# A change to a kernel

A Trainium2 kernel in Tile. Each change is traced through the code before it is run; then its result is given, and at the end why.

## The inputs

The reference program's inputs, by name, type and shape:

~~~text
x: float32 [32, 128, 128]
ctx_1024: float32 [32, 128, 128]
mask_BxS2_bf1: bool [32, 128]
mask_BxS_ik0: int32 [32, 128]
L0_xattn_Wq: float32 [128, 128]
L0_xattn_bq: float32 [128]
L0_xattn_Wk: float32 [128, 128]
L0_xattn_bk: float32 [128]
L0_xattn_Wv: float32 [128, 128]
L0_xattn_bv: float32 [128]
L0_xattn_Wo: float32 [128, 128]
L0_xattn_bo: float32 [128]
L0_ffn_w_gate: float32 [128, 8]
L0_ffn_w1: float32 [8, 128, 512]
L0_ffn_w2: float32 [8, 512, 128]
L1_xattn_Wq: float32 [128, 1024]
L1_xattn_Wkv: float32 [128, 2048]
L1_xattn_Wout: float32 [1024, 128]
L1_xattn_bout: float32 [128]
L1_ffn_w1: float32 [128, 512]
L1_ffn_b1: float32 [512]
L1_ffn_w2: float32 [512, 128]
L1_ffn_b2: float32 [128]
~~~

## The kernel

This version passes the check below. Parts that the changes do not touch are left out, as marked.

~~~python
import math
from contextlib import ExitStack
import concourse.bass as bass
import concourse.tile as tile
from concourse import mybir
from concourse.masks import make_identity
from concourse._compat import with_exitstack
F16 = mybir.dt.float16
F32 = mybir.dt.float32
I32 = mybir.dt.int32
U8 = mybir.dt.uint8
AF = mybir.ActivationFunctionType
ALU = mybir.AluOpType
AX = mybir.AxisListType
PSUM = bass.MemoryType.PSUM
DRAM = bass.MemoryType.DRAM
@with_exitstack
def xattn_moe_kernel(
    ctx: ExitStack,
    tc: tile.TileContext,
    x, ctxT, mask0, mask1,
    wq0, wk0, wv0, wo0, bq0, bk0, bv0, bo0,
# ... lines 23 to 26 left out
):
    nc = tc.nc
    B, S, D = 32, 128, 128
    T = B * S
    NT = T // 128
    H = 16
    G = T // 512
    E = 8
    WS = 256.0
    IWS = 1.0 / WS
    R8 = 1.0 / math.sqrt(8.0)
    LN256 = math.log(256.0)
    TS = 256
    TJ = TS // 128
    NTILE = (2 * T + E * (TS - 1)) // TS
    REG = T + TS
    NSPARE = NTILE - 2 * T // TS
    NROW = E * REG + NSPARE * TS
    NBW = 4
    const = ctx.enter_context(tc.tile_pool(name="const", bufs=1))
    mp = ctx.enter_context(tc.tile_pool(name="mp", bufs=2))
    mapp = ctx.enter_context(tc.tile_pool(name="mapp", bufs=1))
    drp = ctx.enter_context(tc.tile_pool(name="drp", bufs=1, space=DRAM))
    pools = {}
    def open_psum(stack, **banks):
        for k, n in banks.items():
            pools[k] = stack.enter_context(tc.tile_pool(name=f"ps_{k}", bufs=n, space=PSUM))
    def bank(kind, shape, name, dt=F32):
        return pools[kind].tile(shape, dt, tag=kind, name=name)
    xs = const.tile([128, NT, 128], F32, name="xs")
    xf = x.rearrange("b s d -> (b s) d").rearrange("(t p) d -> p t d", p=128)
    of = out.rearrange("b s d -> (b s) d").rearrange("(t p) d -> p t d", p=128)
    def load_x(g):
        nc.sync.dma_start(xs[:, 4 * g : 4 * g + 4, :], xf[:, 4 * g : 4 * g + 4, :])
    ident = const.tile([128, 128], F32, name="ident")
    make_identity(nc, ident)
    identh = const.tile([128, 128], F16, name="identh")
    nc.vector.tensor_copy(identh, ident)
    ones2 = const.tile([2, 512], F16, name="ones2")
    nc.gpsimd.memset(ones2, 1.0)
    mhalf = const.tile([128, 4], F32, name="mhalf")
    nc.gpsimd.memset(mhalf, -0.5)
    def load_split(pool, stage, src, shape, name):
        hi = pool.tile(shape, F16, name=f"{name}_hi")
        lo = pool.tile(shape, F16, name=f"{name}_lo")
# ... lines 72 to 79 left out
        for c in range(0, n, step):
            st = stage.tile([shape[0], step], F32, tag="stage", name=f"st_{name}_{c}")
# ... lines 82 to 87 left out
    def load_bias_rows(pool, stage, src, n, name, scale):
        rows = pool.tile([2, n], F16, name=f"{name}_rows")
        st = stage.tile([1, 512], F32, tag="bst", name=f"bst_{name}", bufs=1)
        nc.sync.dma_start(st[:, :n], src)
        lo = stage.tile([1, 512], F16, tag="blo", name=f"blo_{name}", bufs=1)
        nc.scalar.activation(rows[0:1, :], st[:, :n], AF.Copy, scale=scale)
        nc.vector.scalar_tensor_tensor(
            lo[:, :n], st[:, :n], scale, rows[0:1, :], ALU.mult, ALU.subtract
        )
        nc.sync.dma_start(rows[1:2, :], lo[:, :n])
        return rows
    def mm3(o, a, b, first=True, last=True):
        ah, al = a
        bh, bl = b
        nc.tensor.matmul(o, ah, bl, start=first, stop=False)
        nc.tensor.matmul(o, ah, bh, start=False, stop=False)
        nc.tensor.matmul(o, al, bh, start=False, stop=last)
    def split(hi, lo, src, scale=1.0):
        nc.scalar.activation(hi, src, AF.Copy, scale=scale)
        if scale == 1.0:
            nc.vector.tensor_tensor(lo, src, hi, ALU.subtract)
        else:
            nc.vector.scalar_tensor_tensor(lo, src, scale, hi, ALU.mult, ALU.subtract)
    def layer_norm(t0, n, name, st, on_act):
        def stats(j):
            def f():
                if j == 0:
                    st["mv"] = pools["ln"].tile([128, n, 2], F32, tag=f"mv{n}", name=f"mv_{name}_{t0}")
                b6 = pools["ln"].tile([128, 6], F32, tag="bst6", name=f"bs_{name}_{t0}_{j}")
                nc.vector.bn_stats(b6, xs[:, t0 + j, :])
                nc.vector.bn_aggr(st["mv"][:, j, :], b6)
            return f
        def root():
            mv = st["mv"]
            rstd = pools["ln"].tile([128, n], F32, tag=f"rstd{n}", name=f"rs_{name}_{t0}")
            nc.vector.tensor_scalar(rstd, mv[:, :, 1], 1e-5, None, ALU.add)
            nc.gpsimd.tensor_tensor(rstd, rstd, mhalf[:, :n], ALU.pow)
            st["rstd"] = rstd
            if on_act:
                nb = pools["ln"].tile([128, n], F32, tag=f"nb{n}", name=f"nb_{name}_{t0}")
                nc.vector.scalar_tensor_tensor(nb, mv[:, :, 0], -1.0, rstd, ALU.mult, ALU.mult)
                st["nb"] = nb
        def norm(j):
            def f():
                if j == 0:
                    st["xn"] = pools["ln"].tile([128, n, 128], F32, tag=f"xn{n}{name}", name=f"xn_{name}_{t0}")
                xn, src = st["xn"][:, j, :], xs[:, t0 + j, :]
                if on_act:
                    nc.scalar.activation(
                        xn, src, AF.Identity, bias=st["nb"][:, j : j + 1], scale=st["rstd"][:, j : j + 1]
                    )
                else:
                    nc.gpsimd.tensor_scalar(
                        xn, src, st["mv"][:, j, 0:1], st["rstd"][:, j : j + 1], ALU.subtract, ALU.mult
                    )
            return f
        return [stats(j) for j in range(n)], root, [norm(j) for j in range(n)]
    def transpose_split(t0, n, name, xn):
        w = 128 * n
        p = bank("mm", [128, 512], f"lnps_{name}_{t0}")
        for j in range(n):
            nc.tensor.transpose(p[:, 128 * j : 128 * j + 128], xn[:, j, :], ident)
        hi = pools["ln"].tile([128, w], F16, tag=f"xnh{n}", name=f"xnh_{name}_{t0}")
        lo = pools["ln"].tile([128, w], F16, tag=f"xnl{n}", name=f"xnl_{name}_{t0}")
        split(hi, lo, p[:, :w])
        return hi, lo
    def col(p, j, w=128):
        return p[0][:, w * j : w * j + w], p[1][:, w * j : w * j + w]
    class Plan:
        def __init__(self):
            self.items = []
        def at(self, pos, *fns, step=0.0):
            for i, fn in enumerate(fns):
                self.items.append((pos + step * i, len(self.items), fn))
        def run(self, until=None):
            self.items.sort(key=lambda e: e[:2])
            while self.items and (until is None or self.items[0][0] < until):
                self.items.pop(0)[2]()
    xd = drp.tile([NROW, 128], F32, name="xd")
    yd = drp.tile([NTILE * TS, 128], F32, name="yd")
    wd = drp.tile([E * 128, 2048], F16, name="wd")
    posi = const.tile([128, G, 2, 4], I32, name="posi")
    posf = const.tile([128, G, 2, 4], F32, name="posf")
    ypos = const.tile([128, G, 2, 4], I32, name="ypos")
    gate = const.tile([128, G, 2, 4], F32, name="gate")
    iot = const.tile([128, E], F32, name="iot")
    eoff = const.tile([128, E], F32, name="eoff")
    bcur = const.tile([128, E], F32, name="bcur")
    ltri = const.tile([128, 128], F16, name="ltri")
    onesq = const.tile([128, 128], F16, name="onesq")
    zrow = const.tile([128, 128], F32, name="zrow")
    def free_order(ins, key):
        tc.declare_no_dep(ins.ins, group=key, reason="rows of distinct slots")
        tc.add_to_no_dep_group(key, ins.ins)
    def route_init():
        nc.gpsimd.iota(iot, [[-1, E]], base=E, channel_multiplier=0, allow_small_or_imprecise_dtypes=True)
        nc.gpsimd.iota(eoff, [[REG, E]], base=0, channel_multiplier=0, allow_small_or_imprecise_dtypes=True)
        nc.gpsimd.tensor_copy(bcur, eoff)
        nc.gpsimd.memset(ltri, 1.0)
        nc.gpsimd.affine_select(
            out=ltri, in_=ltri, pattern=[[1, 128]], compare_op=ALU.is_gt, fill=0.0, base=0, channel_multiplier=-1
        )
        nc.gpsimd.memset(onesq, 1.0)
        nc.gpsimd.memset(zrow, 0.0)
        free_order(
            nc.sync.dma_start(
                xd[E * REG :, :].rearrange("(a p) d -> p a d", p=128),
                zrow.unsqueeze(1).to_broadcast([128, NSPARE * TJ, 128]),
            ), "xd"
        )
    def tl(shape, dt, nm):
        return mapp.tile(shape, dt, tag=nm, name=nm)
    KM = T // TS
    ktile = tl([128, E, KM], F32, "ktile")
    upper = tl([128, E, E], F32, "upper")
    tio = tl([128, NTILE], F32, "tio")
    tsl = tl([128, NTILE], F32, "tsl")
    sh = [128, 4, E]
    def bc(t):
        return t.unsqueeze(2).to_broadcast(sh)
    def route(g):
        st = {}
        stats, root, norms = layer_norm(4 * g, 4, "moe", st, True)
        def u_tr():
            st["xt"] = transpose_split(4 * g, 4, "moe", st["xn"])
        def u_logit():
            psl = bank("mm", [128, 4, E], f"psl_{g}")
            for j in range(4):
                mm3(psl[:, j, :], col(st["xt"], j), Wg)
            lg = mp.tile(sh, F32, tag="lg", name=f"lg_{g}")
            nc.vector.tensor_scalar(lg, psl, IWS, None, ALU.mult)
            st["lg"] = lg
            st["o"] = mp.tile([128, 2, 4, E], F32, tag="o12", name=f"o12_{g}")
            st["m"] = mp.tile([128, 2, 4], F32, tag="m12", name=f"m12_{g}")
        def u_top(k):
            def f():
                lg, o, m = st["lg"], st["o"], st["m"]
                nc.vector.tensor_reduce(m[:, k, :], lg, AX.X, ALU.max)
                eq = mp.tile(sh, F32, tag="eq", name=f"eq_{g}_{k}")
                nc.vector.tensor_tensor(eq, lg, bc(m[:, k, :]), ALU.is_equal)
                nc.vector.tensor_tensor(eq, eq, iot.unsqueeze(1).to_broadcast(sh), ALU.mult)
                ix = mp.tile([128, 4], F32, tag="ix", name=f"ix_{g}_{k}")
                nc.vector.tensor_reduce(ix, eq, AX.X, ALU.max)
                nc.vector.tensor_tensor(o[:, k], iot.unsqueeze(1).to_broadcast(sh), bc(ix), ALU.is_equal)
                if k == 0:
                    nc.vector.scalar_tensor_tensor(lg, o[:, 0], -3.0e38, lg, ALU.mult, ALU.add)
                else:
                    st["sel"] = mp.tile(sh, F16, tag="sel", name=f"sel_{g}")
                    nc.vector.tensor_tensor(st["sel"], o[:, 0], o[:, 1], ALU.add)
            return f
        def u_rank():
            o = st["o"]
            sel = st["sel"]
            pr = bank("mm", [128, 5, E], f"pr_{g}")
            for j in range(4):
                nc.tensor.matmul(pr[:, j, :], ltri, sel[:, j, :], start=True, stop=j == 0)
                for i in range(j):
                    nc.tensor.matmul(pr[:, j, :], onesq, sel[:, i, :], start=False, stop=i == j - 1)
            for i in range(4):
                nc.tensor.matmul(pr[:, 4, :], onesq, sel[:, i, :], start=i == 0, stop=i == 3)
            rk = mp.tile(sh, F32, tag="rk", name=f"rk_{g}")
            nc.vector.tensor_tensor(rk, pr[:, 0:4, :], bcur.unsqueeze(1).to_broadcast(sh), ALU.add)
            nc.vector.tensor_tensor(bcur, pr[:, 4, :], bcur, ALU.add)
            sh2 = [128, 2, 4, E]
            nc.vector.tensor_tensor(o, o, rk.unsqueeze(1).to_broadcast(sh2), ALU.mult)
            nc.vector.tensor_reduce(posf[:, g], o, AX.X, ALU.add)
            nc.vector.tensor_copy(posi[:, g], posf[:, g])
        def u_gate():
            m = st["m"]
            ex = mp.tile([128, 4], F32, tag="ex", name=f"ex_{g}")
            nc.vector.tensor_tensor(ex, m[:, 1, :], m[:, 0, :], ALU.subtract)
            nc.scalar.activation(ex, ex, AF.Exp)
            den = mp.tile([128, 4], F32, tag="den", name=f"den_{g}")
            nc.vector.tensor_scalar(den, ex, 1.0, None, ALU.add)
            nc.vector.reciprocal(gate[:, g, 0, :], den)
            nc.vector.tensor_tensor(gate[:, g, 1, :], ex, gate[:, g, 0, :], ALU.mult)
        def u_scatter(j):
            def f():
                for k in range(2):
                    free_order(
                        nc.gpsimd.indirect_dma_start(
                            xd, bass.IndirectOffsetOnAxis(ap=posi[:, g, k, j : j + 1], axis=0), st["xn"][:, j, :], None
                        ),
                        "xd",
                    )
            return f
        return stats, root, norms, [u_tr, u_logit, u_top(0), u_top(1), u_rank, u_gate], [u_scatter(j) for j in range(4)]
    def map_init():
        nc.gpsimd.iota(ktile, [[0, E], [TS, KM]], base=0, channel_multiplier=0, allow_small_or_imprecise_dtypes=True)
        nc.gpsimd.memset(upper, 1.0)
        nc.gpsimd.affine_select(
            out=upper, in_=upper, pattern=[[1, E], [-1, E]], compare_op=ALU.is_ge, fill=0.0, base=0, channel_multiplier=0
        )
        nc.gpsimd.iota(tio, [[1, NTILE]], base=0, channel_multiplier=0, allow_small_or_imprecise_dtypes=True)
        nc.gpsimd.iota(tsl, [[TS, NTILE]], base=0, channel_multiplier=0, allow_small_or_imprecise_dtypes=True)
    psa = ctx.enter_context(ExitStack())
    open_psum(psa, mm=2, sq=2, st=3, av=1)
    with ExitStack() as c0:
        wp = c0.enter_context(tc.tile_pool(name="w0", bufs=1))
        pools["ln"] = c0.enter_context(tc.tile_pool(name="ln0", bufs=2))
        sp = c0.enter_context(tc.tile_pool(name="s0", bufs=2))
        pp = c0.enter_context(tc.tile_pool(name="p0", bufs=4))
        stage = c0.enter_context(tc.tile_pool(name="stage0", bufs=2))
        W = {}
        NB = 4
        qzs, kpb, qds, kds, mds, vaug = {}, {}, {}, {}, {}, {}
        z16 = wp.tile([128, 512], F16, name="z16")
        rows16 = wp.tile([16, 2, 512], F16, name="rows16")
        def init_qz(i):
            def f():
                qz = wp.tile([128, 4, 4, 512], F16, name=f"qz_{i}")
                nc.gpsimd.memset(qz.rearrange("p a b t -> p (a b t)").bitcast(F32), 0.0)
                qzs[i] = qz
                qd = drp.tile([H, 32, 512], F16, name=f"qd_{i}")
                mds[i] = drp.tile([H, 2, 512], F16, name=f"md_{i}")
                nc.sync.dma_start(qd[:, 24, :], rows16[:, 0, :])
                nc.sync.dma_start(qd[:, 25:27, :], z16[:32, :])
                qds[i] = qd
            return f
        def init_kp(i):
            def f():
                kp = wp.tile([128, 4, 512], F16, name=f"kp_{i}")
                kd = drp.tile([H, 32, 512], F16, name=f"kd_{i}")
                nc.sync.dma_start(kd[:, 25:27, :], rows16)
                nc.sync.dma_start(kd[:, 27:32, :], z16[:80, :])
                for r in range(4):
                    nc.sync.dma_start(
                        kp[32 * r + 25 : 32 * r + 32, :, :], kd[4 * r : 4 * r + 4, 25:32, :].rearrange("p a t -> a p t")
                    )
                kpb[i] = kp
                kds[i] = kd
            return f
        def init_vz(i):
            def f():
                vz = wp.tile([128, 4, H, 32], F32, name=f"vz_{i}")
                nc.gpsimd.memset(vz, 0.0)
                nc.gpsimd.memset(vz[:, :, :, 8:9], 1.0)
                vaug[i] = vz
            return f
        def front(g, plan, base):
            st = {}
            stats, root, norms = layer_norm(4 * g, 4, "l0", st, True)
            def u_load():
                st["cf"] = sp.tile([128, 512], F32, tag="cf", name=f"cf_l0_{g}")
                nc.sync.dma_start(st["cf"], ctxT[:, 512 * g : 512 * g + 512])
                mu = sp.tile([128, 512], U8, tag="mu", name=f"mu_{g}")
                nc.sync.dma_start(mu, mask0[:, 512 * g : 512 * g + 512].to_broadcast([128, 512]))
                st["mu"] = mu
            def u_ctx():
                ch = sp.tile([128, 512], F16, tag="ch", name=f"ch_l0_{g}")
                cl = sp.tile([128, 512], F16, tag="cl", name=f"cl_l0_{g}")
                nc.scalar.copy(ch, st["cf"])
                nc.gpsimd.tensor_tensor(cl, st["cf"], ch, ALU.subtract)
                st["cx"] = (ch, cl)
            def u_mask():
                mu = st["mu"]
                mfill = sp.tile([16, 512], F16, tag="mfill", name=f"mfill_{g}")
                nc.vector.tensor_scalar(mfill, mu[:16, :], 10000.0, -10000.0, ALU.mult, ALU.add)
                nc.sync.dma_start(kds[g % NB][:, 24, :], mfill)
                muf = sp.tile([128, 512], F32, tag="muf", name=f"muf_{g}")
                nc.gpsimd.tensor_copy(muf, mu)
                st["muf"] = muf
            def u_k():
                psk = bank("mm", [128, 512], f"psk_{g}")
                mm3(psk, W["k"], st["cx"])
                kf = sp.tile([128, 512], F32, tag="kf", name=f"kf_{g}", bufs=1)
                nc.scalar.activation(kf, psk, AF.Identity, bias=W["bk"], scale=IWS)
                nc.gpsimd.tensor_tensor(kf, kf, st["muf"], ALU.mult)
                st["kf"] = kf
            def u_k2():
                kf = st["kf"]
                kh = sp.tile([128, 512], F16, tag="kh", name=f"kh_{g}")
                kl = sp.tile([128, 512], F16, tag="kl", name=f"kl_{g}")
                nc.scalar.copy(kh, kf)
                nc.gpsimd.tensor_tensor(kl, kf, kh, ALU.subtract)
                for slot, t in ((0, kh), (1, kh), (2, kl)):
                    nc.sync.dma_start(kds[g % NB][:, 8 * slot : 8 * slot + 8, :], t)
            def u_k3():
                for r in range(4):
                    nc.sync.dma_start(
                        kpb[g % NB][32 * r : 32 * r + 25, :, :],
                        kds[g % NB][4 * r : 4 * r + 4, 0:25, :].rearrange("p a t -> a p t"),
                    )
            def u_tr():
                st["xt"] = transpose_split(4 * g, 4, "l0", st["xn"])
            def u_q():
                psq = bank("mm", [128, 512], f"psq_{g}")
                mm3(psq, W["q"], st["xt"])
                qf = sp.tile([128, 512], F32, tag="qf", name=f"qf_{g}", bufs=1)
                nc.scalar.activation(qf, psq, AF.Identity, bias=W["bq"], scale=IWS * R8)
                qh = sp.tile([128, 512], F16, tag="qh", name=f"qh_{g}")
                ql = sp.tile([128, 512], F16, tag="ql", name=f"ql_{g}")
                nc.scalar.copy(qh, qf)
                nc.gpsimd.tensor_tensor(ql, qf, qh, ALU.subtract)
                for slot, t in ((0, qh), (2, qh), (1, ql)):
                    nc.sync.dma_start(qds[g % NB][:, 8 * slot : 8 * slot + 8, :], t)
            def u_q2():
                for r in range(4):
                    nc.sync.dma_start(
                        qzs[g % NB][32 * r : 32 * r + 27, :, r, :],
                        qds[g % NB][4 * r : 4 * r + 4, 0:27, :].rearrange("p a t -> a p t"),
                    )
            def u_v():
                psv = bank("mm", [128, 512], f"psv_{g}")
                for j in range(4):
                    o = psv[:, 128 * j : 128 * j + 128]
                    mm3(o, col(st["cx"], j), W["v"], last=False)
                    nc.tensor.matmul(o, ones2[:, :128], W["bv"], start=False, stop=True)
                psv4 = psv.rearrange("p (j h d) -> p j h d", j=4, h=H)
                nc.scalar.activation(vaug[g % (NB - 1)][:, :, :, 0:8], psv4, AF.Copy, scale=IWS)
            plan.at(base - 68, u_load)
            plan.at(base - 61, u_ctx)
            plan.at(base - 60, u_mask)
            plan.at(base - 60, *stats, step=0.5)
            plan.at(base - 58, root)
            plan.at(base - 55, *norms, step=0.3)
            plan.at(base - 53, u_k)
            plan.at(base - 51.5, u_tr)
            plan.at(base - 50, u_k2)
            plan.at(base - 48, u_q)
            plan.at(base - 45, u_k3)
            plan.at(base - 44.6, u_q2)
            plan.at(base - 28.5, u_v)
        def maxes(g, plan, base):
            m = sp.tile([128, 4, 4, 4], F32, tag="m", name=f"m0_{g}", bufs=3)
            st = {}
            def unit(j, p):
                def f():
                    qz, kp = qzs[g % NB], kpb[g % NB]
                    tok = slice(128 * j, 128 * j + 128)
                    sq = bank("sq", [128, 4, 128], f"sq_{g}_{j}_{p}")
                    for r in range(4):
                        nc.tensor.matmul(sq[:, r, :], qz[:, p, r, tok], kp[:, p, tok], start=True, stop=True)
                    nc.vector.tensor_reduce(m[:, j, :, p], sq, AX.X, ALU.max)
                return f
            def fin():
                mab = sp.tile([128, 4, 16, 2], F16, tag="mab", name=f"mab_{g}")
                mf = m.rearrange("q j r p -> q j (r p)")
                nc.vector.tensor_scalar(mf, mf, -LN256, None, ALU.add)
                nc.vector.tensor_scalar(mab[:, :, :, 0], mf, -1e-4, None, ALU.mult)
                nc.vector.scalar_tensor_tensor(mab[:, :, :, 1], mab[:, :, :, 0], -10000.0, mf, ALU.mult, ALU.subtract)
                st["mab"] = mab
            def fin2():
                psm = bank("mm", [32, 512], f"psm_{g}", F16)
                for j in range(4):
                    nc.tensor.transpose(
                        psm[:, 128 * j : 128 * j + 128], st["mab"][:, j, :, :].rearrange("q h a -> q (h a)"), identh
                    )
                mt = sp.tile([32, 512], F16, tag="mt", name=f"mt_{g}")
                nc.scalar.copy(mt, psm)
                nc.sync.dma_start(mds[g % NB], mt)
            def fin3():
                for r in range(4):
                    nc.sync.dma_start(
                        qzs[g % NB][32 * r + 25 : 32 * r + 27, :, r, :],
                        mds[g % NB][4 * r : 4 * r + 4, :, :].rearrange("p a t -> a p t"),
                    )
            plan.at(base - 27, *[unit(j, p) for j in range(4) for p in range(4)])
            plan.at(base - 11, fin)
            plan.at(base - 9.7, fin2)
            plan.at(base - 7.5, fin3)
        def attend(g, plan, base):
            state = {}
            def scores(j, p):
                def f():
                    qz, kp = qzs[g % NB], kpb[g % NB]
                    tok = slice(128 * j, 128 * j + 128)
                    pf = pp.tile([128, 4, 128], F32, tag="pf", name=f"pf_{g}_{j}_{p}")
                    st = bank("st", [128, 4, 128], f"st_{g}_{j}_{p}")
                    nc.tensor.matmul(st, kp[:, p, tok], qz[:, p, :, tok], start=True, stop=True)
                    nc.scalar.activation(pf, st, AF.Exp)
                    state[(j, p)] = pf
                return f
            def values(j, p):
                def f():
                    vz = vaug[g % (NB - 1)]
                    if p == 0:
                        state["av"] = bank("av", [128, 4, 128], f"av_{g}_{j}")
                    av = state["av"]
                    pf = state.pop((j, p))
                    for r in range(4):
                        nc.tensor.matmul(
                            av[32 * r : 32 * r + 32, p, :], vz[:, j, 4 * r + p, :], pf[:, r, :],
                            start=True, stop=True, tile_position=(0, 32 * r),
                        )
                    if p == 3:
                        ot = sp.tile([128, 4, 128], F32, tag="ot", name=f"ot_{g}_{j}")
                        nc.scalar.copy(ot, av)
                        state[("ot", j)] = ot
                return f
            def norm(j):
                def f():
                    ot = state.pop(("ot", j))
                    pst = bank("mm", [128, 4, 4, 32], f"pst_{g}_{j}")
                    for p in range(4):
                        nc.tensor.transpose(pst[:, p].rearrange("q r c -> q (r c)"), ot[:, p, :], ident)
                    rd = sp.tile([128, 4, 4], F32, tag="rd", name=f"rd_{g}_{j}")
                    nc.vector.reciprocal(rd, pst[:, :, :, 8])
                    on = sp.tile([128, 4, 4, 8], F32, tag="on", name=f"on_{g}_{j}")
                    nc.vector.tensor_tensor(
                        on.rearrange("q r p d -> q p r d"), pst[:, :, :, 0:8],
                        rd.unsqueeze(3).to_broadcast([128, 4, 4, 8]), ALU.mult,
                    )
                    state[("on", j)] = on
                return f
            def turn(j):
                def f():
                    on = state.pop(("on", j))
                    pst = bank("mm", [128, 512], f"pst_{g}_{j}")
                    nc.tensor.transpose(pst[:, :128], on.rearrange("q r p d -> q (r p d)"), ident)
                    oh = sp.tile([128, 128], F16, tag="oh", name=f"oh_{g}_{j}")
                    ol = sp.tile([128, 128], F16, tag="ol", name=f"ol_{g}_{j}")
                    split(oh, ol, pst[:, :128])
                    state[("o", j)] = (oh, ol)
                return f
            def finish(j):
                def f():
                    pso = bank("mm", [128, 512], f"pso_{g}_{j}")
                    mm3(pso[:, :128], state.pop(("o", j)), W["o"], last=False)
                    nc.tensor.matmul(pso[:, :128], ones2[:, :128], W["bo"], start=False, stop=True)
                    xt = xs[:, 4 * g + j, :]
                    nc.vector.scalar_tensor_tensor(xt, pso[:, :128], IWS, xt, ALU.mult, ALU.add)
                return f
            lag = 2.4
            for j in range(4):
                for p in range(4):
                    plan.at(base + 4 * j + p, scores(j, p))
                    plan.at(base + 4 * j + p + lag, values(j, p))
                e = base + 4 * j + 3 + lag
                plan.at(e + 1.4, norm(j))
                plan.at(e + 3.2, turn(j))
                plan.at(e + 5.1, finish(j))
        def wprep(e):
            st = {}
            def load():
                st["w"] = stage.tile([128, 2, 512], F32, tag="wst", name=f"wst_{e}", bufs=1)
                nc.sync.dma_start(st["w"][:, 0, :], w1e[:, 512 * e : 512 * e + 512])
                nc.sync.dma_start(st["w"][:, 1, :], w2e[:, 512 * e : 512 * e + 512])
            def cut():
                w = st["w"]
                wt = stage.tile([128, 4, 512], F16, tag="wt", name=f"wt_{e}", bufs=1)
                nc.scalar.activation(wt[:, 0::2, :], w, AF.Copy, scale=WS)
                nc.vector.scalar_tensor_tensor(wt[:, 1::2, :], w, WS, wt[:, 0::2, :], ALU.mult, ALU.subtract)
                st["wt"] = wt
            def store():
                nc.sync.dma_start(wd[128 * e : 128 * e + 128, :], st["wt"].rearrange("p a b -> p (a b)"))
            return load, cut, store
        plan = Plan()
        def setup_w():
            W["k"] = load_split(wp, stage, wk0, [128, 128], "wk0")
            bks = wp.tile([128, 1], F32, name="bks")
            nc.sync.dma_start(bks, bk0)
            W["bk"] = bks
            W["q"] = load_split(wp, stage, wq0, [128, 128], "wq0")
            bqs = wp.tile([128, 1], F32, name="bqs")
            nc.sync.dma_start(bqs, bq0)
            nc.scalar.mul(bqs, bqs, R8)
            W["bq"] = bqs
        def setup_v():
            W["v"] = load_split(wp, stage, wv0, [128, 128], "wv0")
            W["bv"] = load_bias_rows(wp, stage, bv0, 128, "bv0", WS)
            W["o"] = load_split(wp, stage, wo0, [128, 128], "wo0")
            W["bo"] = load_bias_rows(wp, stage, bo0, 128, "bo0", WS)
        Wg = []
        def setup_g():
            Wg.extend(load_split(const, stage, wg, [128, 8], "wg"))
# ... lines 554 to 592 left out
        tiles = tl([128, E], F32, "tiles")
# ... lines 594 to 638 left out
    def expert_tiles(mo, wrow, rowi, plan):
        st = {}
        wbuf = [mo.tile([128, 4, 512], F16, name=f"wbuf_{i}", bufs=1) for i in range(NBW)]
        def xload(t):
            def f():
                v = nc.sync.value_load(rowi[0:1, t : t + 1], min_val=0, max_val=NROW - TS)
                xt = mo.tile([128, TJ, 128], F32, tag="xt", name=f"xt_{t}", bufs=4)
                nc.sync.dma_start(xt, xd[bass.ds(v, TS), :].rearrange("(a p) d -> p a d", p=128))
                st[("x", t)] = xt
            return f
        def wload(t):
            def f():
                v = nc.sync.value_load(wrow[0:1, t : t + 1], min_val=0, max_val=(E - 1) * 128)
                nc.sync.dma_start(wbuf[t % NBW].rearrange("p a b -> p (a b)"), wd[bass.ds(v, 128), :])
            return f
        def turn(t):
            def f():
                xt = st.pop(("x", t))
                p = bank("mm", [128, 512], f"psxt_{t}")
                for j in range(TJ):
                    nc.tensor.transpose(p[:, 128 * j : 128 * j + 128], xt[:, j, :], ident)
                hi = mo.tile([128, TS], F16, tag="xth", name=f"xth_{t}", bufs=3)
                lo = mo.tile([128, TS], F16, tag="xtl", name=f"xtl_{t}", bufs=3)
                split(hi, lo, p[:, :TS])
                st[("t", t)] = (hi, lo)
            return f
        def hidden(t, half):
            def f():
                xt = st[("t", t)]
                wb = wbuf[t % NBW]
                if half == 0:
                    st[("h", t)] = (
                        mo.tile([128, 4, TS], F16, tag="hh", name=f"hh_{t}"),
                        mo.tile([128, 4, TS], F16, tag="hl", name=f"hl_{t}"),
# ... lines 673 to 682 left out
        def outp(t, j):
            def f():
# ... lines 685 to 693 left out
                if j == TJ - 1:
                    y = mo.tile([128, TJ, 128], F32, tag="y", name=f"y_{t}", bufs=3)
# ... lines 696 to 706 left out
    HG = 2 * G
    HT = 256
    with ExitStack() as c0:
        wp = c0.enter_context(tc.tile_pool(name="w1", bufs=1))
        pools["ln"] = c0.enter_context(tc.tile_pool(name="ln1", bufs=2))
        kvp = c0.enter_context(tc.tile_pool(name="kv1", bufs=3))
        xp = c0.enter_context(tc.tile_pool(name="x1", bufs=2))
        vp = c0.enter_context(tc.tile_pool(name="v1", bufs=1))
        c1 = c0.enter_context(ExitStack())
        mo = c1.enter_context(tc.tile_pool(name="mo", bufs=2))
        stage = c1.enter_context(tc.tile_pool(name="stage1", bufs=2))
        wrow, rowi, slots = tile_map()
# ... lines 719 to 721 left out
        def setup_l1():
            L1["q"] = load_split(wp, stage, wq1, [128, 1024], "wq1")
            L1["o"] = load_split(wp, stage, wout1, [128, 8, 128], "wout1")
            L1["w1"] = load_split(wp, stage, w1f, [128, 512], "w1f")
            L1["w2"] = load_split(wp, stage, w2f, [128, 4, 128], "w2f")
            L1["bo"] = load_bias_rows(wp, stage, bout1, 128, "bout1", WS)
            L1["b1"] = load_bias_rows(wp, stage, b1f, 512, "b1f", WS)
            L1["b2"] = load_bias_rows(wp, stage, b2f, 128, "b2f", WS * WS)
        hot = wp.tile([65, H, 128], F16, name="hot1")
        negk = wp.tile([65, 128], F16, name="negk")
        mrow = [wp.tile([65, HT], F16, name=f"mrow1_{i}") for i in range(2)]
        vaug = []
        for i in range(3):
            vh = vp.tile([128, H, 65], F16, name=f"vh1_{i}")
            nc.gpsimd.memset(vh[:, :, 64:65], 1.0)
            vaug.append((vh, vp.tile([128, H, 64], F16, name=f"vl1_{i}")))
        def setup_rows():
            hotf = stage.tile([65, H], F32, tag="hotf", name="hotf1", bufs=1)
# ... lines 740 to 751 left out
        def ctx_units(h):
            st = {}
            def load():
                st["cf"] = xp.tile([128, HT], F32, tag="cf", name=f"cf_l1_{h}")
                nc.sync.dma_start(st["cf"], ctxT[:, HT * h : HT * h + HT])
            def load_mask():
                st["mi"] = xp.tile([65, HT], I32, tag="mi", name=f"mi_{h}")
                nc.sync.dma_start(st["mi"][64:65, :], mask1[:, HT * h : HT * h + HT])
            def cut():
                ch = xp.tile([128, HT], F16, tag="ch", name=f"ch_l1_{h}", bufs=4)
                cl = xp.tile([128, HT], F16, tag="cl", name=f"cl_l1_{h}", bufs=4)
                split(ch, cl, st["cf"])
                cxs[h] = (ch, cl)
            def masks():
                mr = mrow[h % 2]
                nc.vector.tensor_scalar(mr[64:65, :], st["mi"][64:65, :], -1000.0, 1000.0, ALU.mult, ALU.add)
            return load, cut, load_mask, masks
        def k_units(h):
            st = {}
            def unit(cp):
                def f():
                    if cp == 0:
                        kq[("k", h)] = kvp.tile([128, 2, 8, HT], F16, tag="k2", name=f"k2_{h}")
                    if cp % 2 == 0:
                        st["kl"] = xp.tile([128, 4, HT], F16, tag="klt", name=f"klt_{h}_{cp}")
# ... lines 777 to 789 left out
        def q_units(h):
            st = {}
            stats, root, norms = layer_norm(2 * h, 2, "l1", st, False)
            def u_tr():
                st["xt"] = transpose_split(2 * h, 2, "l1", st["xn"])
            def unit(cp):
                def f():
                    if cp == 0:
                        kq[("q", h)] = kvp.tile([128, 2, 8, HT], F16, tag="q2", name=f"q2_{h}")
                        kq[("ql", h)] = kvp.tile([128, 8, HT], F16, tag="ql", name=f"ql1_{h}")
# ... lines 800 to 812 left out
        def combine(t):
            g, j = t // 4, t % 4
            st = {}
            def gather():
                for k in range(2):
                    yg = mp.tile([128, 128], F32, tag="yg", name=f"yg_{t}_{k}", bufs=4)
                    nc.gpsimd.indirect_dma_start(
                        yg, None, yd, bass.IndirectOffsetOnAxis(ap=ypos[:, g, k, j : j + 1], axis=0)
                    )
                    st[k] = yg
            def add():
                xt = xs[:, t, :]
                for k in range(2):
                    nc.vector.scalar_tensor_tensor(xt, st[k], gate[:, g, k, j : j + 1], xt, ALU.mult, ALU.add)
            return gather, add
        def maxes(h):
            st = {}
            def unit(j, p):
                def f():
                    if j == 0 and p == 0:
                        st["m"] = xp.tile([128, 2, H], F32, tag="m", name=f"m1_{h}")
                    k2, q2 = kq[("k", h)], kq[("q", h)]
                    tok = slice(128 * j, 128 * j + 128)
                    sq = bank("sq", [128, 4, 128], f"sq1_{h}_{j}_{p}")
                    par = p % 2
                    for r in range(4):
                        c = 4 * (p // 2) + r
                        nc.tensor.matmul(sq[:, r, :], q2[:, par, c, tok], k2[:, par, c, tok], start=True, stop=True)
                    nc.vector.tensor_reduce(st["m"][:, j, 8 * (p // 2) + par : 8 * (p // 2) + 8 : 2], sq, AX.X, ALU.max)
                return f
            def fin():
                m = st["m"]
                nc.vector.tensor_scalar(m, m, -LN256, None, ALU.add)
            def fin2():
                mr = mrow[h % 2]
                psm = bank("mm", [16, 512], f"psm1_{h}")
                for j in range(2):
                    nc.tensor.transpose(psm[:, 128 * j : 128 * j + 128], st["m"][:, j, :], ident)
                split(mr[0:16, :], mr[32:48, :], psm[:, :HT])
            return [unit(j, p) for j in range(2) for p in range(4)], fin, fin2
        def v_unit(t, c):
            def f():
                vh, vl = vaug[t % 3]
                p = bank("mm", [128, 512], f"psv1_{t}_{c}")
                mm3(p, col(cxs[t // 2], t % 2), col(Wv, c, 512))
                split(vh[:, 8 * c : 8 * c + 8, 0:64], vl[:, 8 * c : 8 * c + 8, :],
                      p.rearrange("p (h d) -> p h d", d=64), IWS)
            return f
        state = {}
        def scores(t, p):
            def f():
# ... lines 864 to 869 left out
                pf = pp.tile([128, 4, 128], F32, tag="pf", name=f"pf1_{t}_{p}")
                ph = pp.tile([128, 4, 128], F16, tag="ph", name=f"ph1_{t}_{p}")
                pl = pp.tile([128, 4, 128], F16, tag="pl", name=f"pl1_{t}_{p}")
                s = bank("st", [128, 4, 128], f"st1_{t}_{p}")
                for i in range(4):
                    c = 4 * (p // 2) + i
                    hd = 2 * c + par
                    o = s[:, i, :]
                    nc.tensor.matmul(o, k2[rows, par, c, tok], ql[rows, c, tok], start=True, stop=False)
                    nc.tensor.matmul(o, k2[:, par, c, tok], q2[:, par, c, tok], start=False, stop=False)
                    nc.tensor.matmul(o, negk[64:65, :], mr[64:65, tok], start=False, stop=False)
                    nc.tensor.matmul(o, hot[:, hd, :], mr[:, tok], start=False, stop=True)
                nc.scalar.activation(ph, s, AF.Exp)
                nc.scalar.activation(pf, s, AF.Exp)
# ... lines 884 to 886 left out
        def values(t, p):
            def f():
                if p == 0:
                    state[("on", t)] = sp.tile([128, H, 64], F32, tag="on", name=f"on1_{t}")
# ... lines 891 to 895 left out
                for i in range(4):
                    hd = 2 * (4 * (p // 2) + i) + par
                    nc.tensor.matmul(av[:, i, :], ph[:, i, :], vh[:, hd, :], start=True, stop=False)
                    nc.tensor.matmul(av[:, i, 0:64], ph[:, i, :], vl[:, hd, :], start=False, stop=False)
                    nc.tensor.matmul(av[:, i, :], pl[:, i, :], vh[:, hd, :], start=False, stop=True)
                rd = sp.tile([128, 4], F32, tag="rd", name=f"rd1_{t}_{p}")
                nc.vector.reciprocal(rd, av[:, :, 64])
# ... lines 903 to 907 left out
        def turn_o(t, c):
            def f():
                onf = state[("on", t)].rearrange("p h d -> p (h d)")
                if c == 0:
                    state[("o", t)] = (
                        sp.tile([128, 8, 128], F16, tag="oh", name=f"o1h_{t}"),
                        sp.tile([128, 8, 128], F16, tag="ol", name=f"o1l_{t}"),
                    )
                oh, ol = state[("o", t)]
                pst = bank("mm", [128, 4, 128], f"pst1_{t}_{c}")
                for i in range(4):
                    cc = 4 * c + i
                    nc.tensor.transpose(pst[:, i, :], onf[:, 128 * cc : 128 * cc + 128], ident)
                split(oh[:, 4 * c : 4 * c + 4, :], ol[:, 4 * c : 4 * c + 4, :], pst)
            return f
        def finish(t):
            def f():
                oh, ol = state.pop(("o", t))
                wo = L1["o"]
                pso = bank("mm", [128, 512], f"pso1_{t}")
                for c in range(8):
                    mm3(pso[:, :128], (oh[:, c, :], ol[:, c, :]), (wo[0][:, c, :], wo[1][:, c, :]),
                        first=c == 0, last=False)
                nc.tensor.matmul(pso[:, :128], ones2[:, :128], L1["bo"], start=False, stop=True)
                xt = xs[:, t, :]
                nc.vector.scalar_tensor_tensor(xt, pso[:, :128], IWS, xt, ALU.mult, ALU.add)
            return f
        def ffn(h):
            st = {}
            stats, root, norms = layer_norm(2 * h, 2, "ffn", st, False)
            def u_tr():
                st["xt"] = transpose_split(2 * h, 2, "ffn", st["xn"])
                st["h"] = (
                    sp.tile([128, 4, HT], F16, tag="fh", name=f"fh_{h}"),
                    sp.tile([128, 4, HT], F16, tag="fl", name=f"fl_{h}"),
                )
            def u_h(fp):
                def fn():
                    hh, hl = st["h"]
                    psh = bank("mm", [128, 2, HT], f"psf_{h}_{fp}")
                    for i in range(2):
                        f = 2 * fp + i
                        mm3(psh[:, i, :], col(L1["w1"], f), st["xt"], last=False)
                        nc.tensor.matmul(psh[:, i, :], L1["b1"][:, 128 * f : 128 * f + 128], ones2[:, :HT], start=False, stop=True)
                    fs = slice(2 * fp, 2 * fp + 2)
                    nc.scalar.activation(hh[:, fs, :], psh, AF.Relu)
                    nc.vector.scalar_tensor_tensor(hl[:, fs, :], psh, 0.0, hh[:, fs, :], ALU.max, ALU.subtract)
                return fn
            def u_y(j):
                def fn():
                    hh, hl = st["h"]
                    w2 = L1["w2"]
                    if j == 0:
                        st["psy"] = bank("mm", [128, 4, 128], f"psfy_{h}")
                    o = st["psy"][:, j, :]
                    for f in range(4):
                        a = (hh[:, f, 128 * j : 128 * j + 128], hl[:, f, 128 * j : 128 * j + 128])
                        mm3(o, a, (w2[0][:, f, :], w2[1][:, f, :]), first=f == 0, last=False)
                    nc.tensor.matmul(o, ones2[:, :128], L1["b2"], start=False, stop=True)
                    if j == 1:
                        yo = sp.tile([128, 2, 128], F32, tag="yo", name=f"yo_{h}")
                        nc.vector.scalar_tensor_tensor(
                            yo, st["psy"][:, 0:2, :], IWS * IWS, xs[:, 2 * h : 2 * h + 2, :], ALU.mult, ALU.add
                        )
                        nc.sync.dma_start(of[:, 2 * h : 2 * h + 2, :], yo)
                return fn
            return stats, root, norms, u_tr, [u_h(0), u_h(1)], [u_y(0), u_y(1)]
        plan = Plan()
        moe = Plan()
        expert_tiles(mo, wrow, rowi, moe)
        early = 2
        for h in range(early):
            load, cut, load_mask, masks = ctx_units(h)
            moe.at(h, load_mask)
            moe.at(-8 + 0.1 * h, load)
            moe.at(-7 + 2 * h, cut)
            moe.at(4 + h, masks)
            moe.at(-6.5 + 2 * h, *k_units(h), step=0.4)
        for t in range(3):
            moe.at(-2 + t, v_unit(t, 0), v_unit(t, 1), step=0.4)
        moe.at(3, setup_rows)
        moe.at(5, slots)
        moe.at(7, setup_l1)
        moe.run()
        c1.close()
        psa.close()
        open_psum(c0, mm=3, sq=1, st=2, av=2)
        sp = c0.enter_context(tc.tile_pool(name="s1", bufs=2))
        pp = c0.enter_context(tc.tile_pool(name="p1", bufs=4))
        lag = 1.7
        for h in range(HG):
            base = 8.0 * h
            if h >= early:
                load, cut, load_mask, masks = ctx_units(h)
                plan.at(base - 30, load)
                plan.at(base - 12, load_mask)
                plan.at(base - 16, cut)
                plan.at(base - 4, masks)
                plan.at(base - 14, *k_units(h), step=0.7)
            for i in range(2):
                gather, add = combine(2 * h + i)
                plan.at(base - 28 + 2 * i, gather)
                plan.at(base - 22 + i, add)
            stats, root, norms, u_tr, qs = q_units(h)
            plan.at(base - 20, *stats, step=0.5)
            plan.at(base - 19, root)
            plan.at(base - 17.5, *norms, step=0.5)
            plan.at(base - 15.5, u_tr)
            plan.at(base - 13.65, *qs, step=0.7)
            units, fin, fin2 = maxes(h)
            plan.at(base - 9, *units, step=0.75)
            plan.at(base - 3.2, fin)
            plan.at(base - 2.6, fin2)
            for i in range(2):
                t = 2 * h + i
                b = base + 4 * i
                if t >= 3:
                    plan.at(b - 4.3, v_unit(t, 0), v_unit(t, 1), step=1.0)
                for p in range(4):
                    plan.at(b + p, scores(t, p))
                    plan.at(b + p + lag, values(t, p))
                plan.at(b + 3 + lag + 0.5, turn_o(t, 0), turn_o(t, 1), step=0.8)
                plan.at(b + 3 + lag + 2.2, finish(t))
            stats, root, norms, u_tr, hs, ys = ffn(h)
            e = base + 7 + lag + 2.4
            plan.at(e, *stats, step=0.4)
            plan.at(e + 0.8, root)
            plan.at(e + 2, *norms, step=0.4)
            plan.at(e + 3.6, u_tr)
            plan.at(e + 4.6, *hs, step=1.0)
            plan.at(e + 6.8, *ys, step=0.9)
        plan.run()
_OUTS = [((32, 128, 128), "float32")]
def _layout(i):
    import numpy as np
    c = np.ascontiguousarray
    a = {k: np.asarray(v) for k, v in i.items()}
    return [
        a["x"],
        c(a["ctx_1024"].reshape(4096, 128).T),
        c(a["mask_BxS2_bf1"]).view(np.uint8).reshape(1, 4096),
        a["mask_BxS_ik0"].reshape(1, 4096),
        c(a["L0_xattn_Wq"].T),
        c(a["L0_xattn_Wk"].T),
        c(a["L0_xattn_Wv"].T),
        c(a["L0_xattn_Wo"].T),
        a["L0_xattn_bq"].reshape(128, 1),
        a["L0_xattn_bk"].reshape(128, 1),
        a["L0_xattn_bv"].reshape(1, 128),
        a["L0_xattn_bo"].reshape(1, 128),
        a["L0_ffn_w_gate"],
        c(a["L0_ffn_w1"].transpose(1, 0, 2)).reshape(128, 4096),
        c(a["L0_ffn_w2"].reshape(8, 4, 128, 128).transpose(2, 0, 1, 3)).reshape(128, 4096),
        a["L1_xattn_Wq"],
        a["L1_xattn_Wkv"],
        c(a["L1_xattn_Wout"].reshape(8, 128, 128).transpose(1, 0, 2)).reshape(128, 1024),
        a["L1_xattn_bout"].reshape(1, 128),
        a["L1_ffn_w1"],
        a["L1_ffn_b1"].reshape(1, 512),
        c(a["L1_ffn_w2"].reshape(4, 128, 128).transpose(1, 0, 2)).reshape(128, 512),
        a["L1_ffn_b2"].reshape(1, 128),
    ]
def kernel(**inputs):
    import numpy as _np
    import concourse.bacc as _bacc
    import concourse.tile as _tile
    from concourse import mybir as _mybir
    from concourse.bass_utils import run_bass_kernel_spmd as _run
    nc = _bacc.Bacc("TRN2", target_bir_lowering=False, num_devices=1)
    arrays, args = {}, []
    for n, a in enumerate(_layout(inputs)):
        a = _np.ascontiguousarray(a)
        arrays[f"in_{n}_dram"] = a
        args.append(nc.dram_tensor(f"in_{n}_dram", a.shape, _mybir.dt.from_np(a.dtype), kind="ExternalInput").ap())
    for i, (shape, dtype) in enumerate(_OUTS):
        dt = _mybir.dt.from_np(_np.dtype(dtype))
        args.append(nc.dram_tensor(f"out_{i}_dram", shape, dt, kind="ExternalOutput").ap())
    with _tile.TileContext(nc, schedule_with_timeline_sim=True) as tc:
        xattn_moe_kernel(tc, *args)
    r = _run(nc, [arrays], core_ids=[0])
    return r.results[0]["out_0_dram"]
~~~

## The check

Each version is built for the chip and then run in the instruction-level simulator with its race detector on. The run must end, and the outputs must be finite and agree with the reference within bounds. A version can fail by a data race, a semaphore race, a deadlock, NaN or inf, wrong values, a read of memory that it has not written, or a refusal by the build. The simulator fills memory that was never written with NaN and refuses most reads of bytes that still belong to an earlier tile. Tile gives a tile its slot at its first write; tiles of one tag take their slots in the order in which the code first writes them, while other ready work may be reordered; a deadlock over slots is found when the kernel is built.

## Change 1, to the kernel above

~~~diff
--- before.py
+++ after.py
@@ -328,23 +328,23 @@
             st = {}
             stats, root, norms = layer_norm(4 * g, 4, "l0", st, True)
             def u_load():
-                st["cf"] = sp.tile([128, 512], F32, tag="cf", name=f"cf_l0_{g}")
+                st["cf"] = sp.tile([128, 512], F32, tag="cf", name=f"cf_l0_{g}", bufs=1)
                 nc.sync.dma_start(st["cf"], ctxT[:, 512 * g : 512 * g + 512])
                 mu = sp.tile([128, 512], U8, tag="mu", name=f"mu_{g}")
                 nc.sync.dma_start(mu, mask0[:, 512 * g : 512 * g + 512].to_broadcast([128, 512]))
                 st["mu"] = mu
             def u_ctx():
-                ch = sp.tile([128, 512], F16, tag="ch", name=f"ch_l0_{g}")
-                cl = sp.tile([128, 512], F16, tag="cl", name=f"cl_l0_{g}")
+                ch = sp.tile([128, 512], F16, tag="ch", name=f"ch_l0_{g}", bufs=3)
+                cl = sp.tile([128, 512], F16, tag="cl", name=f"cl_l0_{g}", bufs=3)
                 nc.scalar.copy(ch, st["cf"])
                 nc.gpsimd.tensor_tensor(cl, st["cf"], ch, ALU.subtract)
                 st["cx"] = (ch, cl)
             def u_mask():
                 mu = st["mu"]
-                mfill = sp.tile([16, 512], F16, tag="mfill", name=f"mfill_{g}")
+                mfill = sp.tile([16, 512], F16, tag="mfill", name=f"mfill_{g}", bufs=1)
                 nc.vector.tensor_scalar(mfill, mu[:16, :], 10000.0, -10000.0, ALU.mult, ALU.add)
                 nc.sync.dma_start(kds[g % NB][:, 24, :], mfill)
-                muf = sp.tile([128, 512], F32, tag="muf", name=f"muf_{g}")
+                muf = sp.tile([128, 512], F32, tag="muf", name=f"muf_{g}", bufs=1)
                 nc.gpsimd.tensor_copy(muf, mu)
                 st["muf"] = muf
             def u_k():
@@ -1082,7 +1082,9 @@
     for i, (shape, dtype) in enumerate(_OUTS):
         dt = _mybir.dt.from_np(_np.dtype(dtype))
         args.append(nc.dram_tensor(f"out_{i}_dram", shape, dt, kind="ExternalOutput").ap())
-    with _tile.TileContext(nc, schedule_with_timeline_sim=True) as tc:
-        xattn_moe_kernel(tc, *args)
+    with _tile.TileContext(nc) as tc:
+        e = _mybir.EngineType
+        with tc.manual_schedule(engines={e.PE, e.Activation, e.DVE, e.SP}):
+            xattn_moe_kernel(tc, *args)
     r = _run(nc, [arrays], core_ids=[0])
     return r.results[0]["out_0_dram"]
~~~

### Trace

1. The diff, hunk by hunk.
- `u_load`: tag `cf` in pool `s0` gets `bufs=1` (the pool default is 2). Its shape is [128, 512] F32.
- `u_ctx`: tags `ch` and `cl` get `bufs=3` instead of 2. Each is [128, 512] F16.
- `u_mask`: tags `mfill` (F16) and `muf` (F32) get `bufs=1`.
- `kernel()`: `schedule_with_timeline_sim=True` goes. The call is wrapped in `tc.manual_schedule(engines={e.PE, e.Activation, e.DVE, e.SP})`, and Pool is not in the set. Every pool tag and PSUM bank of the kernel is touched indirectly, since those four engines now follow the written order.

2. Space. Per partition in `s0`, `cf` falls by 2048 B, `muf` by 2048 B and `mfill` by 1024 B. `ch` and `cl` each grow by 1024 B. The net is -3072 B, so SBUF need shrinks. No PSUM count moves.

3. What the schedule change asks. On a fixed-order engine, a first write that needs a slot is safe when the old holder's last access is earlier in the written order. Otherwise it waits on an instruction written behind it, and if that one is on the same engine this closes a cycle. The test per tag is therefore the number of tiles alive at once in written order against `bufs`. The group spacing of layer 0 is in the omitted lines. `attend` fills `base + 4 * j + p`, 16 positions, so a spacing of 16 is used below.

4. `cf` with one slot. `plan.at(base - 68, u_load)` writes it. `u_ctx` at base-61 reads it twice, with `nc.scalar.copy(ch, st["cf"])` and the Pool subtract. The next group's load sits at base-52. Taking bases 0, 16 and 112: load/read at -68/-61, -52/-45 and 44/51. One tile is alive, so one slot is enough. Can Pool be late with the subtract? The load then waits for it, and the subtract needs only `cf`, `ch` and a `cl` slot, all settled earlier.

5. `ch` and `cl` with three slots. First write is at base-61. The last read is `mm3(o, col(st["cx"], j), W["v"], last=False)` in `u_v` at base-28.5. For base 0 the next first writes come at -45, -29 and -13. The write at -29 comes before the read at -28.5, so three tiles are alive. Two slots in one fixed order across all engines would have closed a cycle: the `ch` copy of group 2 waiting for `u_v` of group 0 behind it. The fourth write, at -13, follows -28.5. A middle trip with base 64 gives writes at 3, 19, 35 and 51 with the read at 35.5. Three slots cover it.

6. `muf` and `mfill` with one slot. `muf` is written by Pool at base-60 and read by Pool in `u_k` at base-53. The next write is at base-44. Could Pool, which remains free, issue the next `nc.gpsimd.tensor_copy(muf, mu)` before the multiply on `kf`? It needs the slot, which that multiply releases, so it cannot be ready. `mfill` is written and sent out by DMA in one unit, 16 positions before the next. The DVE write waits for the earlier DMA, which is earlier on SP. `mu` keeps 2 slots: -68 to -60, next at -52.

7. The other layer-0 tags.
- `kf` lives -53 to -50 and `qf` within `u_q`; one slot each.
- `kh` and `kl` are consumed in `u_k2`, `qh` and `ql` in `u_q`.
- `m` lives -27 to -11, next at -11; at most two against 3.
- `mab` lives -11 to -9.7.
- `pf` lives k to k+2.4, three alive against 4.
- `ot` lives 1.4 positions, and `on` 1.8.
- `av` has one bank: written in `values(j, 0)` to `values(j, 3)` and evacuated by `nc.scalar.copy(ot, av)` in the latter, before `values(j+1, 0)`.
- Every printed `mm` use drains in its own unit.

8. Are the hand-rotated buffers stale or overwritten? `qz` of g+4 is written at 64-44.6 = 19.4, after the last scores at 15. `vz` of g+3 is written at 48-28.5 = 19.5, after values at 17.4. They are tracked tiles, so these writes are ordered behind those reads by waits.

9. Layer 1, spacing 8, also falls under the fixed order.
- `cf`: -30 to -16, next writes -22 and -14; two alive against 2.
- `ch`/`cl`: -16 to 0.7, next -8, 0 and 8; three against 4.
- `mi`: -12 to -4, next at -4; two against 2.
- `k2`: -14 to 7, next -6, 2 and 10; three against 3.
- `q2`, `ql`: -13.65 to 7, next -5.65, 2.35 and 10.35; three against 3.
- `yg`: gathers at -28 and -26 fill four slots, adds at -22 and -21 free them, and the next gather is at -20.

10. Tags shared by `l1` and `ffn`. `mv2`: `l1` is alive at phases 4 to 7 modulo 8, and `ffn` starts at base+11.1, phase 3.1 to 5.5. That gives two against 2. `xnh2`: `l1` starts at -15.5 (phase 0.5) and ends near -8.75 (phase 7.25) if there are eight q units; that count is left out. `ffn` runs from 14.7 to 16.7, phase 6.7 to 0.7. Overlaps are pairs: 6.7 to 7.25, then 0.5 to 0.7. Two slots hold.

11. Layer-1 rest. `on` spans b+1.7 to b+6.0 with the next at b+5.7; two against 2. `oh`, `ol`, `fh`, `fl` span less than one period. `st["psy"]` holds one `mm` bank from e+6.8 to e+7.7 while single-unit users have two more of `mm=3`. `sq=1` drains in its unit. `ph` and `pl` overlap by two against 4.

12. Omitted lines. The plan positions of `route` and `wprep` (which has `bufs=1` stages `wst` and `wt`), all of `tile_map`, and the positions in `expert_tiles` are left out. A tag there that needed reordering cannot be seen, and no fault is inferred.

13. Races and values. No instruction or operand changes. `free_order` drops order only among writers of `xd`: in the printed lines, scattered rows and the spare rows from `E * REG`. These are disjoint, so a new time order does not make them collide. Reads of `xd` stay tracked. A PSUM bank touched by two engines needs semaphores, as the Trainium skill says under PSUM bank collisions; Tile derives those from accesses rather than from the schedule choice. Indirect DMA stays on Pool.

14. Weighing. The main fault class opened is a slot cycle under fixed order. The riskiest new access is the `ch` write of group g+2, at base-29 against `u_v` at base-28.5, and `bufs=3` closes it. The reductions to one slot all have their last read before the next write. The omitted placements leave some risk of a deadlock at build. The forecast is that the version passes.

Verdict before the run: it passes the check (chance of passing: 79 in 100).

### Result

The version passed the check.

## Why change 1 passed

A near version deadlocked:

~~~text
DeadlockException: Deadlock detected!
Tile ch_l0_2_397 (needed by I-399, InstTensorCopy from kernel.py::339) is waiting for a slot of tag 'ch' of pool 's0' (bufs=2); all of that tag's slots are held by ch_l0_0_197, ch_l0_1_291.
If the tiles on a line above must be live at the same time, raise bufs= for their tag or give some of them another tag.
  line 1085, in kernel: with _tile.TileContext(nc, linearize=True) as tc:
~~~

From that version to this one:

~~~diff
--- before.py
+++ after.py
@@ -329,5 +329,5 @@
             stats, root, norms = layer_norm(4 * g, 4, "l0", st, True)
             def u_load():
-                st["cf"] = sp.tile([128, 512], F32, tag="cf", name=f"cf_l0_{g}")
+                st["cf"] = sp.tile([128, 512], F32, tag="cf", name=f"cf_l0_{g}", bufs=1)
                 nc.sync.dma_start(st["cf"], ctxT[:, 512 * g : 512 * g + 512])
                 mu = sp.tile([128, 512], U8, tag="mu", name=f"mu_{g}")
@@ -335,6 +335,6 @@
                 st["mu"] = mu
             def u_ctx():
-                ch = sp.tile([128, 512], F16, tag="ch", name=f"ch_l0_{g}")
-                cl = sp.tile([128, 512], F16, tag="cl", name=f"cl_l0_{g}")
+                ch = sp.tile([128, 512], F16, tag="ch", name=f"ch_l0_{g}", bufs=3)
+                cl = sp.tile([128, 512], F16, tag="cl", name=f"cl_l0_{g}", bufs=3)
                 nc.scalar.copy(ch, st["cf"])
                 nc.gpsimd.tensor_tensor(cl, st["cf"], ch, ALU.subtract)
@@ -342,8 +342,8 @@
             def u_mask():
                 mu = st["mu"]
-                mfill = sp.tile([16, 512], F16, tag="mfill", name=f"mfill_{g}")
+                mfill = sp.tile([16, 512], F16, tag="mfill", name=f"mfill_{g}", bufs=1)
                 nc.vector.tensor_scalar(mfill, mu[:16, :], 10000.0, -10000.0, ALU.mult, ALU.add)
                 nc.sync.dma_start(kds[g % NB][:, 24, :], mfill)
-                muf = sp.tile([128, 512], F32, tag="muf", name=f"muf_{g}")
+                muf = sp.tile([128, 512], F32, tag="muf", name=f"muf_{g}", bufs=1)
                 nc.gpsimd.tensor_copy(muf, mu)
                 st["muf"] = muf
@@ -1083,6 +1083,8 @@
         dt = _mybir.dt.from_np(_np.dtype(dtype))
         args.append(nc.dram_tensor(f"out_{i}_dram", shape, dt, kind="ExternalOutput").ap())
-    with _tile.TileContext(nc, linearize=True) as tc:
-        xattn_moe_kernel(tc, *args)
+    with _tile.TileContext(nc) as tc:
+        e = _mybir.EngineType
+        with tc.manual_schedule(engines={e.PE, e.Activation, e.DVE, e.SP}):
+            xattn_moe_kernel(tc, *args)
     r = _run(nc, [arrays], core_ids=[0])
     return r.results[0]["out_0_dram"]
~~~

The riskiest place is the `ch` tag once Activation and PE follow the written order. `u_ctx` first writes `ch` at base-61, and `u_v` last reads it at base-28.5. With the assumed spacing of 16, group 0 writes at -61, group 1 at -45 and group 2 at -29, while group 0's last read comes at -28.5. Three tiles are alive, and `bufs=3` on `ch` and `cl` holds them. The fourth write, at -13, follows that read.

The near version keeps the default two slots under `linearize=True`. Its message shows exactly this: `ch_l0_2_397`, needed by I-399, waits while `ch_l0_0_197` and `ch_l0_1_291` hold both slots. The read that should free group 0 is likely the one in `u_v`; the message does not name it.

The deciding rule comes from the message and the stated slot rule: in one fixed order across all engines a tag needs as many slots as tiles alive at once. The kernel before the change passed with two slots, likely because `schedule_with_timeline_sim=True` left ready work free to move ahead.

Two things that bear on this wait differ together: `bufs=3` on `ch` and `cl`, and `manual_schedule` in place of `linearize=True`. Two slots under `manual_schedule` were not run. The cuts of `cf`, `muf` and `mfill` to one slot hold because each last read precedes the next write.

On a chip. No chip run of this version is shown, and a pass in the simulator leaves that open.

The trace in hindsight. The forecast was right. Step 5 decided it: it counted three live `ch` tiles and named the two-slot cycle between group 2's copy and group 0's `u_v`, and the near version's message names the same three tiles. Steps 5 to 11 were recounted from the printed positions and agree. Step 3 rested on a guessed spacing of 16 and on its reading of `manual_schedule`; step 10 rested on eight q units, whose code is left out. Step 12 left open `route`, `wprep`, `tile_map` and `expert_tiles`; the pass settles that this build finds no slot cycle there. It does not confirm the exact spacing.

To carry over. When a Tile kernel moves from free scheduling to a written order on some engines, count for each tag the tiles whose first write comes before the oldest one's last read in that order. Compare the count with `bufs`.
